# A change to a kernel

A Trainium2 kernel in raw Bass. Each change is traced through the code before it is run; then its result is given, and at the end why.

## The inputs

The reference program's inputs, by name, type and shape:

~~~text
x: float32 [16, 256, 256]
ctx_1024: float32 [16, 256, 256]
L0_attn_A_log: float32 [256, 16]
L0_attn_W_delta: float32 [256, 64]
L0_attn_W_dt: float32 [64, 256]
L0_attn_b_dt: float32 [256]
L0_attn_W_B: float32 [256, 16]
L0_attn_W_C: float32 [256, 16]
L0_attn_D: float32 [256]
L0_ffn_gate_kernel: float32 [256, 64]
L0_ffn_w0: float32 [64, 256, 512]
L0_ffn_w1: float32 [64, 256, 512]
L0_ffn_wo: float32 [64, 512, 256]
~~~

## The kernel

This version passes the check below. Parts that the changes do not touch are left out, as marked.

~~~python
from contextlib import ExitStack
import concourse.bass as bass
from concourse import mybir
ALU = mybir.AluOpType
ACT = mybir.ActivationFunctionType
AX_X = mybir.AxisListType.X
F32 = mybir.dt.float32
F16 = mybir.dt.float16
BF16 = mybir.dt.bfloat16
I32 = mybir.dt.int32
U32 = mybir.dt.uint32
P = 128
B, L, D = 16, 256, 256
N = 16
R = 64
E, F = 64, 512
DC = D // P
FC = F // P
TOK = B * L
TT = TOK // P
NP = B // 2
PT = 2 * L
PTT = PT // P
EPS = 1e-5
BIG = 1e30
DIRS = 2
ROWS = L // DIRS
SEG = 4
SW = L // SEG
LAG = 3
STEPS = ROWS + LAG * (SEG - 1)
BLK = 4
BR = ROWS // BLK
HALF = SEG * B
# ... lines 35 to 80 left out
def refined_scales(dve, nc, sem, count, mv, var, rstd, nmr):
# ... lines 82 to 88 left out
    nc.vector.tensor_scalar(t, t, -0.5, 1.5, ALU.mult, ALU.add).then_inc(sem, 1)
# ... lines 90 to 92 left out
    nc.vector.scalar_tensor_tensor(out=t, in0=mv[:, :, 0], scalar=-1.0, in1=r, op0=ALU.mult,
                                   op1=ALU.mult).then_inc(sem, 1)
# ... lines 95 to 101 stand in the diff
        two = lambda name, shape, dt=F32: [sb(f"{name}{u}", shape, dt) for u in range(2)]
        free = K.cx[:, :, :].rearrange("p t d -> p (t d)")
        pair_slot = lambda i: free[:, i * DC * PT:(i + 1) * DC * PT].rearrange("p (c t) -> p c t", c=DC)
        row_slot = lambda i: free[:, 4 * DC * PT + i * PT:4 * DC * PT + (i + 1) * PT]
        az, mz, ez, lz = (pair_slot(i) for i in range(4))
# ... lines 107 to 117 stand in the diff
        stats = sb("st_stats", [P, PTT, 6])
        stats_d = sb("st_stats_d", [P, PTT, 6])
        mv = two("st_mv", [P, PTT, 2])
        mv_d = two("st_mv_d", [P, PTT, 2])
        log = two("st_log", [P, PTT])
        log_d = two("st_log_d", [P, PTT])
        rough = two("st_rough", [P, PTT])
        rough_d = two("st_rough_d", [P, PTT])
        half = two("st_half", [P, PTT])
        half_d = two("st_half_d", [P, PTT])
# ... lines 128 to 139 stand in the diff
        h_sb = [sb(f"st_h{i}", [P, DC, PT]) for i in range(HRING)]
        hc_sb = [sb(f"st_hc{i}", [P, DC, PT]) for i in range(RING)]
        y_sb = sb("st_y", [P, DC, PT])
        cx = two("st_cx", [P, PTT, D])
        s_sb = sb("st_s", [P, PTT, D])
        ct_sb = sb("st_ct", [P, DC, PT])
        st_sb = sb("st_st", [P, DC, PT])
        sq = sb("st_sq", [P, DC, PT])
        sq2 = sq[:, 0, :]
# ... lines 149 to 152 left out
        w_ps = [ps(f"st_w{i}", [P, PT]) for i in range(2)]
        w_in, a_in, a_exp, a_ok = sem("w_in"), sem("a_in"), sem("a_exp"), sem("a_ok")
        raw, set_up, da0, diag_ok = sem("st_raw"), sem("st_set_up"), sem("st_da0"), sem("st_diag_ok")
        x_in = [sem(f"x_in{g}") for g in range(NP)]
        parts, mean_ok, logs, rough_ok, fine, scale_ok = (
            sem("st_" + x) for x in ("parts", "mean_ok", "logs", "rough_ok", "fine", "scale_ok"))
# ... lines 159 to 167 stand in the diff
        b_in = [sem(f"st_b_in{i}") for i in range(BRING)]
        c_in = [sem(f"st_c_in{i}") for i in range(CRING)]
        c_ok, u_ok, da_ok, h_ok, hc_ok, summed, y_out = (
            sem("st_" + x) for x in ("c_ok", "u_ok", "da_ok", "h_ok", "hc_ok", "summed", "y_out"))
        ctx_in = [sem(f"st_ctx_in{u}") for u in range(2)]
        y_tr, x_ok, aa_ok, s_ok = sem("st_y_tr"), sem("st_x_ok"), sem("st_aa_ok"), sem("st_s_ok")
        ct_tr, ct_ok, st_tr, st_ok = sem("st_ct_tr"), sem("st_ct_ok"), sem("st_st_tr"), sem("st_st_ok")
        sq_ok, sq2_ok, d_mm, d_ok = sem("st_sq_ok"), sem("st_sq2_ok"), sem("st_d_mm"), sem("st_d_ok")
        stored = [sem(f"st_stored{u}") for u in range(2)]
        K.wave_in = sem("wave_in")
# ... lines 178 to 180 left out
        real = lambda p: 0 <= p < NP
# ... lines 182 to 185 left out
        def _(sp):
            def load_x(p):
                sp.dma_start(K.x[:, p * PTT:(p + 1) * PTT, :],
                             K.x_dram[p * PT:(p + 1) * PT, :].rearrange("(t p) d -> p t d", p=P)).then_inc(x_in[p], 16)
            def load_ctx(p):
                if p >= 2:
                    sp.wait_ge(ct_tr, (p - 2) * 2 + 2)
                    sp.wait_ge(aa_ok, p - 1)
                sp.dma_start(cx[p % 2][:, :, :], K.ctx_dram[2 * p:2 * p + 2, :, :].rearrange("b (h p) d -> p (b h) d",
# ... lines 195 to 202 stand in the diff
                    sp.wait_ge(bc_out[p % 2], p // 2 * 16 + 16)
                if k >= BRING:
                    sp.wait_ge(u_ok, k - BRING + 1)
                sp.dma_start(b_sb[k % BRING], K.bc_dram[p, n:n + 1, :].broadcast_to([P, PT])
                             ).then_inc(b_in[k % BRING], 16)
            def load_c(k):
# ... lines 209 to 211 left out
                sp.dma_start(c_sb[k % CRING], K.bc_dram[p, N + n:N + n + 1, :].broadcast_to([P, PT])
                             ).then_inc(c_in[k % CRING], 16)
            def store_dist(p):
# ... lines 215 to 230 stand in the diff
            load_ctx(1)
            store_bc(0)
            for k in range(BRING):
# ... lines 234 to 255 stand in the diff
            nc.gpsimd.memset(K.ident[:, :], 0.0).then_inc(raw, 1)
            nc.gpsimd.memset(ones[:, :], 1.0).then_inc(raw, 1)
            nc.gpsimd.memset(eps[:, :], EPS).then_inc(raw, 1)
# ... lines 259 to 261 left out
            nc.gpsimd.memset(K.wave[:, :], 0.0).then_inc(set_up, 1)
# ... lines 263 to 269 left out
            def add_max(p):
                pool.wait_ge(soft_ok, p + 1)
                pool.wait_ge(z_ok, p * 2 + 2)
                nc.gpsimd.tensor_tensor(delta[p % 2][:, :, :], delta[p % 2][:, :, :], mz, ALU.add).then_inc(delta_ok, 1)
            def times_x(p):
                pool.wait_ge(delta_ok, p + 1)
                pool.wait_ge(xt_ok, p * 2 + 2)
                nc.gpsimd.tensor_tensor(dx[p % 2][:, :, :], delta[p % 2][:, :, :], xt[p % 2][:, :, :],
                                        ALU.mult).then_inc(dx_ok, 1)
            def times_b(k):
# ... lines 280 to 285 left out
                nc.gpsimd.tensor_tensor(u_sb[k % URING][:, :, :], dx[p % 2][:, :, :], over_chunks(b_sb[k % BRING]),
                                        ALU.mult).then_inc(u_ok, 1)
            def add_squares(p):
                pool.wait_ge(sq_ok, p + 1)
# ... lines 290 to 306 stand in the diff
                nc.vector.memset(da_ps[i][:, :], 0.0).then_inc(da0, 1)
            def mean(p):
                dve.wait_ge(x_in[p], 16)
                for t in range(PTT):
                    m = nc.vector.bn_stats(stats[:, t, :], tile(p, t))
                m.then_inc(parts, 1)
                dve.wait_ge(parts, p + 1)
# ... lines 314 to 339 stand in the diff
            def lost(p):
                dve.wait_ge(whole_ok, p + 1)
                nc.vector.scalar_tensor_tensor(out=az, in0=az, scalar=-1.0, in1=ez, op0=ALU.mult,
                                               op1=ALU.add).then_inc(lost_ok, 1)
# ... lines 344 to 351 left out
            def times_c(k):
                dve.wait_ge(h_ok, k * DC + DC)
                if k >= RING:
                    dve.wait_ge(summed, k - RING + 1)
                dve.wait_ge(c_ok, k + 1)
                nc.vector.tensor_tensor(hc_sb[k % RING][:, :, :], h_sb[k % HRING][:, :, :],
                                        over_chunks(c_ps[k % 2][:, :]), ALU.mult).then_inc(hc_ok, 1)
# ... lines 359 to 365 stand in the diff
                for t in range(PTT):
                    m = nc.vector.bn_stats(stats_d[:, t, :], tile(p, t))
                m.then_inc(parts_d, 1)
                dve.wait_ge(parts_d, p + 1)
# ... lines 370 to 411 stand in the diff
                    for dh in range(DC):
                        nc.vector.tensor_scalar(diag[:, dh, :], K.ident[:, :], d_skip[:, dh:dh + 1], None,
                                                ALU.mult).then_inc(diag_ok, 1)
# ... lines 415 to 456 stand in the diff
                act.wait_ge(mean_ok, p + 1)
                nc.scalar.activation(log[u][:, :], mv[u][:, :, 1], ACT.Ln, bias=eps[:, :]).then_inc(logs, 1)
                act.wait_ge(logs, p + 1)
                nc.scalar.activation(rough[u][:, :], log[u][:, :], ACT.Exp, scale=-0.5).then_inc(rough_ok, 1)
# ... lines 461 to 467 stand in the diff
                    m = nc.scalar.activation(xn[:, t, :], tile(p, t), ACT.Identity, bias=nmr[u][:, t:t + 1],
                                             scale=rstd[u][:, t:t + 1])
                m.then_inc(norm_ok, 1)
            def take_xt(p, h):
                act.wait_ge(xt_tr, p * 2 + h + 1)
                if p >= 2 and h == 0:
# ... lines 474 to 495 stand in the diff
                    act.wait_ge(lost_ok, p)
                nc.scalar.activation(ez, az, ACT.Exp, scale=-1.0).then_inc(ez_ok, 1)
# ... lines 498 to 502 left out
            def decay(k):
# ... lines 504 to 506 left out
                for dh in range(DC):
# ... lines 508 to 511 left out
                    nc.scalar.activation(by_batch(da_ps[dh][:, :]), by_batch(delta[p % 2][:, dh, :]), ACT.Exp,
                                         scale=a_neg[:, dh, n:n + 1]).then_inc(da_ok, 1)
# ... lines 514 to 523 left out
            def squares(p, ts):
                u = p % 2
                if 0 in ts:
                    act.wait_ge(ctx_in[u], p // 2 * 16 + 16)
                    if p >= 2:
                        act.wait_ge(d_ok, (p - 1) * 2)
                    if p >= 1:
                        act.wait_ge(st_tr, p * 2)
                for t in ts:
                    m = nc.scalar.activation(s_sb[:, t, :], cx[u][:, t, :], ACT.Square, accum_out=aa[u][:, t:t + 1])
                if PTT - 1 in ts:
                    m.then_inc(aa_ok, 1)
            def rough_scale_d(p):
                u = p % 2
                act.wait_ge(mean_d_ok, p + 1)
# ... lines 539 to 559 stand in the diff
                    act.wait_ge(d_mm, p * 2)
                nc.scalar.activation(st_sb[:, h, :], w_ps[h][:, :], ACT.Copy).then_inc(st_ok, 1)
            def square_st(p):
                act.wait_ge(st_ok, p * 2 + 2)
                if p >= 1:
                    act.wait_ge(sq2_ok, p)
                nc.scalar.activation(sq[:, :, :], st_sb[:, :, :], ACT.Square).then_inc(sq_ok, 1)
            def take_d(p, h):
                u = p % 2
                act.wait_ge(d_mm, p * 2 + h + 1)
                if h == 0:
                    act.wait_ge(aa_ok, p + 1)
                    if p >= 2:
# ... lines 573 to 579 stand in the diff
                m.then_inc(d_ok, 1)
            for p, n in slots:
                k = p * N + n
# ... lines 583 to 585 left out
                    take_c(0)
# ... lines 587 to 706 stand in the diff
            def products(p, h):
                pe.wait_ge(st_ok, p * 2 + 2)
                if h == 0:
                    pe.wait_ge(ct_ok, p * 2 + 2)
                    pe.wait_ge(sq2_ok, p + 1)
                of_batch = slice(h * L, (h + 1) * L)
# ... lines 713 to 721 stand in the diff
                if n == 0:
                    if p == 0:
                        pe.wait_ge(diag_ok, DC)
                    else:
                        pe.wait_ge(y_out, p)
                    for dh in range(DC):
                        nc.tensor.matmul(y_ps[:, dh, :], diag[:, dh, :], xt[p % 2][:, dh, :], start=True, stop=False)
                pe.wait_ge(hc_ok, k + 1)
                for dh in range(DC):
                    m = nc.tensor.matmul(y_ps[:, dh, :], K.ident[:, :], hc_sb[k % RING][:, dh, :], start=False,
# ... lines 732 to 764 stand in the diff
def wave_constants(K, pool, done):
# ... lines 766 to 780 left out
def wave(K):
    nc, sem = K.nc, K.sem
    with ExitStack() as c:
        sb = lambda name, shape, dt=F32: c.enter_context(nc.sbuf_tensor(name, shape, dt))
        r = sb("wv_r", [P, STEPS + 1 + LAG, SW + 1])
        MR, CG = 8, 4
# ... lines 787 to 815 left out
        K.code_in = sem("code_in")
# ... lines 817 to 946 left out
    nc, sem = K.nc, K.sem
    with ExitStack() as c:
        sb = lambda name, shape, dt=F32: c.enter_context(nc.sbuf_tensor(name, shape, dt))
# ... lines 950 to 967 left out
        shift = sb("tb_shift", [P, P])
# ... lines 969 to 971 left out
        raw, set_up = sem("tb_raw"), sem("tb_set_up")
# ... lines 973 to 1087 left out
def expand(K):
    nc, sem = K.nc, K.sem
    with ExitStack() as c:
        sb = lambda name, shape, dt=F32: c.enter_context(nc.sbuf_tensor(name, shape, dt))
        ps = lambda name, shape: c.enter_context(nc.psum_tensor(name, shape, F32))
# ... lines 1093 to 1099 left out
        mv = sb("ex_mv", [P, TT, 2])
        var = sb("ex_var", [P, TT])
        rstd = sb("ex_rstd", [P, TT])
        nmr = sb("ex_nmr", [P, TT])
        xn = [sb(f"ex_xn{u}", [P, 2, D]) for u in range(4)]
        xt = [sb(f"ex_xt{u}", [P, DC, L]) for u in range(2)]
# ... lines 1106 to 1116 left out
        e_mm, x_ok = sem("ex_e_mm"), sem("ex_x_ok")
# ... lines 1118 to 1120 left out
        xn_ok, t_ok, xt_ok, l_mm, l_ok = (sem("ex_" + x) for x in ("xn_ok", "t_ok", "xt_ok", "l_mm", "l_ok"))
# ... lines 1122 to 1241 left out
            def normalize(q, u4):
                b = q * 4 + u4
                act.wait_ge(t_ok, after(b - 2))
                act.wait_ge(xn_out[u4], q * 16 + 16)
                settle(act)
                for t in range(2):
                    m = nc.scalar.activation(xn[u4][:, t, :], tile(K.x, b * 2 + t), ACT.Identity,
                                             bias=nmr[:, bass.ds(b * 2 + t, 1)], scale=rstd[:, bass.ds(b * 2 + t, 1)])
                m.then_inc(xn_ok, 1)
# ... lines 1251 to 1296 left out
def route(K):
    nc, sem = K.nc, K.sem
    MG = 8
    groups = 2 * TT // MG
    with ExitStack() as c:
        sb = lambda name, shape, dt=F32: c.enter_context(nc.sbuf_tensor(name, shape, dt))
        ps = lambda name, shape: c.enter_context(nc.psum_tensor(name, shape, F32))
# ... lines 1304 to 1308 left out
        ones = sb("ro_ones", [P, P], BF16)
# ... lines 1310 to 1338 left out
        set_up, raw = sem("ro_set_up"), sem("ro_raw")
# ... lines 1340 to 1482 left out
def experts(K):
    nc, sem = K.nc, K.sem
    with ExitStack() as c:
        sb = lambda name, shape, dt=F32: c.enter_context(nc.sbuf_tensor(name, shape, dt))
        ps = lambda name, shape: c.enter_context(nc.psum_tensor(name, shape, F32))
# ... lines 1488 to 1492 left out
        xt = sb("mo_xt", [P, DC, P])
# ... lines 1494 to 1501 left out
        xt_ok = sem("mo_xt_ok")
# ... lines 1503 to 1609 left out
            def tile(g):
                for m in range(FC):
                    dve.wait_ge(silu_ok, g * FC + (m + 1))
                    dve.wait_ge(down_mm, g * FC + (m + 1))
                    nc.vector.tensor_tensor(inter[m][:, :], silu[m][:, :], h_ps[m][:, P:2 * P],
                                            ALU.mult).then_inc(inter_ok, 1)
                take_turned(g + 1)
                dve.wait_ge(down_mm, g * FC + 2 * FC)
                if not isinstance(g, int):
                    dve.wait_ge(o_out, g * 16)
                nc.vector.tensor_copy(o_sb[:, :], o_ps[:, 0:D]).then_inc(o_ok, 1)
# ... lines 1621 to 1625 left out
def combine(K):
    nc, sem = K.nc, K.sem
    RING, G = 4, 4
# ... lines 1629 to 1635 left out
        rows = lambda k, first=0: bass.ds(first + k * G * P, G * P)
# ... lines 1637 to 1666 left out
    K = Chip()
    K.nc = nc
    with ExitStack() as ctx:
        K.ctx = ctx
        sb = lambda name, shape, dt=F32: ctx.enter_context(nc.sbuf_tensor(name, shape, dt))
        K.sem = lambda name: ctx.enter_context(nc.semaphore(name))
        K.dist_dram = nc.dram_tensor("dist", (B, DIRS, ROWS, L), F32, kind="Internal").ap()
        K.bc_dram = nc.dram_tensor("bc", (NP, 2 * N, PT), F32, kind="Internal").ap()
        K.xn_dram = nc.dram_tensor("xn", (TOK, D), F32, kind="Internal").ap()
        K.outs_dram = nc.dram_tensor("outs", (2 * TOK + P, D), F32, kind="Internal").ap()
        K.x_dram = x.rearrange("b l d -> (b l) d")
        K.ctx_dram = ctx_in
        K.a_log_dram, K.w_delta_dram, K.w_dt_dram, K.b_dt_dram = a_log, w_delta, w_dt, b_dt
        K.w_b_dram, K.w_c_dram, K.d_skip_dram, K.gate_dram = w_b, w_c, d_skip, gate
        K.w0_dram, K.w1_dram, K.wo_dram = w0, w1, wo
        K.out_dram = out.rearrange("b l d -> (b l) d")
        K.x = sb("x", [P, TT, D])
        K.ident = sb("ident", [P, P])
        K.gate = sb("gate", [P, DC, E])
        K.hi = sb("hi", [P, 2, B])
        K.lo = sb("lo", [P, 2, B])
        K.entry0 = sb("entry0", [P, 1])
        K.codes = sb("codes", [P, SEG, BR, 2, SW], F16)
        K.cx = K.codes[:, :, :, :, :].rearrange("p s i a j -> p (s i a j)").bitcast(F32).rearrange(
            "p (t d) -> p t d", d=D)
        with ExitStack() as c_wave:
            K.wave = c_wave.enter_context(nc.sbuf_tensor("wave", [P, STEPS * SW], F32))
# ... lines 1694 to 1701 left out
        K.w = [[sb3(f"w0_{r}", [P, DC, F]), sb3(f"w1_{r}", [P, DC, F]), sb3(f"wo_{r}", [P, FC, D])]
               for r in range(WRING)]
        K.w_in = [K.sem(f"w_in{r}") for r in range(WRING)]
        K.top = sb3("top", [P, 2, TT])
        K.top_at = sb3("top_at", [P, 2, TT])
        K.weight = sb3("weight", [P, 2, TT])
        K.span = sb3("span", [P, E], I32)
        K.choice = sb3("choice", [P, MT + 1], I32)
        K.table = sb3("table", [P, MT + 1], I32)
# ... lines 1711 to 1733 left out
~~~

## The check

Each version is built for the chip and then run in the instruction-level simulator with its race detector on. The run must end, and the outputs must be finite and agree with the reference within bounds. A version can fail by a data race, a semaphore race, a deadlock, NaN or inf, wrong values, a read of memory that it has not written, or a refusal by the build. The simulator fills memory that was never written with NaN and refuses most reads of bytes that still belong to an earlier tile.

## Change 1, to the kernel above

~~~diff
--- before.py
+++ after.py
@@ -95,7 +95,7 @@
 def states(K):
     nc, sem = K.nc, K.sem
     BRING = CRING = 4
-    URING, HRING, RING = 3, 3, 2
+    URING, HRING, RING = 4, 3, 2
     with ExitStack() as c:
         sb = lambda name, shape, dt=F32: c.enter_context(nc.sbuf_tensor(name, shape, dt))
         ps = lambda name, shape: c.enter_context(nc.psum_tensor(name, shape, F32))
@@ -107,11 +107,10 @@
         b_sb = [row_slot(i) for i in range(BRING)]
         c_sb = [row_slot(BRING + i) for i in range(CRING)]
         a_neg = sb("st_a_neg", [P, DC, N])
-        w_delta = sb("st_w_delta", [P, DC, R])
+        w_lb = sb("st_w_lb", [P, DC, R + 2 * N])
         w_dt = sb("st_w_dt", [R, D])
         b_dt = sb("st_b_dt", [P, DC])
         d_skip = sb("st_d_skip", [P, DC])
-        w_bc = sb("st_w_bc", [P, DC, 2 * N])
         eps = sb("st_eps", [P, 1])
         diag = sb("st_diag", [P, DC, P])
         ones = sb("st_ones", [P, P])
@@ -128,12 +127,15 @@
         rstd = two("st_rstd", [P, PTT])
         rstd_d = two("st_rstd_d", [P, PTT])
         nmr = two("st_nmr", [P, PTT])
+        near = two("st_near", [P, PTT])
+        near_d = two("st_near_d", [P, PTT])
+        away = two("st_away", [P, PTT])
+        away_d = two("st_away_d", [P, PTT])
         nmr_d = two("st_nmr_d", [P, PTT])
         aa = two("st_aa", [P, PTT])
         xn = sb("st_xn", [P, PTT, D])
         xt = two("st_xt", [P, DC, PT])
-        low = sb("st_low", [R, PT])
-        bc_sb = sb("st_bc", [2 * N, PT])
+        lb = sb("st_lb", [R + 2 * N, PT])
         delta = two("st_delta", [P, DC, PT])
         dx = two("st_dx", [P, DC, PT])
         u_sb = [sb(f"st_u{i}", [P, DC, PT]) for i in range(URING)]
@@ -159,9 +161,8 @@
         parts_d, mean_d_ok, logs_d, rough_d_ok, fine_d, scale_d_ok = (
             sem("st_" + x + "_d") for x in ("parts", "mean_ok", "logs", "rough_ok", "fine", "scale_ok"))
         norm_ok, xt_tr, xt_ok = sem("st_norm_ok"), sem("st_xt_tr"), sem("st_xt_ok")
-        low_mm, low_ok = sem("st_low_mm"), sem("st_low_ok")
+        lb_mm, lb_ok = sem("st_lb_mm"), sem("st_lb_ok")
         z_mm, z_ok = sem("st_z_mm"), sem("st_z_ok")
-        bc_mm, bc_ok = sem("st_bc_mm"), sem("st_bc_ok")
         ez_ok, lz_ok, whole_ok, lost_ok = (sem("st_" + x) for x in ("ez_ok", "lz_ok", "whole_ok", "lost_ok"))
         soft_ok, delta_ok, dx_ok = sem("st_soft_ok"), sem("st_delta_ok"), sem("st_dx_ok")
         bc_out = [sem(f"st_bc_out{u}") for u in range(2)]
@@ -195,8 +196,8 @@
                                                                                           p=P)
                              ).then_inc(ctx_in[p % 2], 16)
             def store_bc(p):
-                sp.wait_ge(bc_ok, p + 1)
-                sp.dma_start(K.bc_dram[p, :, :], bc_sb[:, :]).then_inc(bc_out[p % 2], 16)
+                sp.wait_ge(lb_ok, p + 1)
+                sp.dma_start(K.bc_dram[p, :, :], lb[R:R + 2 * N, :]).then_inc(bc_out[p % 2], 16)
             def load_b(k):
                 p, n = divmod(k, N)
                 if n == 0:
@@ -215,16 +216,13 @@
                 sp.wait_ge(d_ok, p * 2 + 2)
                 sp.dma_start(K.dist_dram[2 * p:2 * p + 2, :, :, :].rearrange("b z p d -> p (b z) d"),
                              dd[p % 2][:, :, :]).then_inc(stored[p % 2], 16)
-            def load_wave(p):
-                if p == 0:
-                    sp.wait_ge(set_up, 1)
-                sp.wait_ge(stored[p % 2], p // 2 * 16 + 16)
-                for z, rows in enumerate((slice(0, ROWS), slice(None, None, -1))):
-                    for s in range(SEG):
-                        at = z * HALF + s * B + 2 * p
-                        sp.dma_start(K.wave[at:at + 2, s * LAG * SW:(s * LAG + ROWS) * SW].rearrange(
-                                         "b (i j) -> b i j", j=SW),
-                                     K.dist_dram[2 * p:2 * p + 2, z, rows, s * SW:(s + 1) * SW]).then_inc(K.wave_in, 16)
+            def load_wave(p, z, s):
+                rows = slice(None, None, -1) if z else slice(0, ROWS)
+                at = z * HALF + s * B + 2 * p
+                if z == 0 and s == 0:
+                    sp.wait_ge(stored[p % 2], p // 2 * 16 + 16)
+                sp.dma_start(K.wave[at:at + 2, s * LAG * SW:(s * LAG + ROWS) * SW].rearrange("b (i j) -> b i j", j=SW),
+                             K.dist_dram[2 * p:2 * p + 2, z, rows, s * SW:(s + 1) * SW]).then_inc(K.wave_in, 16)
             for p in range(NP):
                 load_x(p)
             load_ctx(0)
@@ -234,22 +232,24 @@
                 load_b(k)
             for k in range(2):
                 load_c(k)
+            sp.wait_ge(set_up, 1)
             for p, n in slots:
                 k = p * N + n
+                if n == 8 and real(p + 1) and p >= 0:
+                    store_bc(p + 1)
                 if real(p) and k + BRING < NP * N:
-                    if n == 11 and real(p + 1):
-                        store_bc(p + 1)
                     load_b(k + BRING)
                 if real(p) and k + 2 < NP * N:
                     load_c(k + 2)
                 if n == 13 and real(p) and real(p + 1) and p >= 1:
                     load_ctx(p + 1)
-                if n == 2 and real(p - 2):
+                if n == 1 and real(p - 2):
                     store_dist(p - 2)
-                if n == 8 and real(p - 2):
-                    load_wave(p - 2)
+                if 4 <= n < 12 and real(p - 2):
+                    load_wave(p - 2, (n - 4) // SEG, (n - 4) % SEG)
             store_dist(NP - 1)
-            load_wave(NP - 1)
+            for s in range(SEG):
+                load_wave(NP - 1, 0, s)
             sp.wait_ge(K.wave_in, 16 * DIRS * SEG * NP)
         @block.gpsimd
         def _(pool):
@@ -290,17 +290,64 @@
                 if p >= 1:
                     pool.wait_ge(d_mm, p * 2)
                 nc.gpsimd.tensor_tensor(sq2, sq[:, 0, :], sq[:, 1, :], ALU.add).then_inc(sq2_ok, 1)
+            def newton(p):
+                u = p % 2
+                pool.wait_ge(rough_ok, p + 1)
+                nc.gpsimd.tensor_tensor(half[u][:, :], rough[u][:, :], rough[u][:, :], ALU.mult).then_inc(fine, 1)
+                pool.wait_ge(mean_ok, p + 1)
+                nc.gpsimd.tensor_scalar(near[u][:, :], mv[u][:, :, 1], EPS, -0.5, ALU.add, ALU.mult).then_inc(fine, 1)
+                nc.gpsimd.tensor_scalar(away[u][:, :], mv[u][:, :, 0], -1.0, None, ALU.mult).then_inc(fine, 1)
+                pool.wait_ge(fine, p * 5 + 3)
+                nc.gpsimd.tensor_tensor(half[u][:, :], half[u][:, :], near[u][:, :], ALU.mult).then_inc(fine, 1)
+                pool.wait_ge(fine, p * 5 + 4)
+                nc.gpsimd.tensor_scalar(half[u][:, :], half[u][:, :], 1.5, None, ALU.add).then_inc(fine, 1)
+                pool.wait_ge(fine, p * 5 + 5)
+                if p >= 2:
+                    pool.wait_ge(norm_ok, (p - 1) * 2)
+                nc.gpsimd.tensor_tensor(rstd[u][:, :], half[u][:, :], rough[u][:, :], ALU.mult).then_inc(scale_ok, 1)
+            def shift(p):
+                u = p % 2
+                pool.wait_ge(scale_ok, p * 2 + 1)
+                nc.gpsimd.tensor_tensor(nmr[u][:, :], away[u][:, :], rstd[u][:, :], ALU.mult).then_inc(scale_ok, 1)
+            def newton_d(p):
+                u = p % 2
+                pool.wait_ge(rough_d_ok, p + 1)
+                nc.gpsimd.tensor_tensor(half_d[u][:, :], rough_d[u][:, :], rough_d[u][:, :],
+                                        ALU.mult).then_inc(fine_d, 1)
+                pool.wait_ge(mean_d_ok, p + 1)
+                nc.gpsimd.tensor_scalar(near_d[u][:, :], mv_d[u][:, :, 1], EPS, -0.5, ALU.add,
+                                        ALU.mult).then_inc(fine_d, 1)
+                nc.gpsimd.tensor_scalar(away_d[u][:, :], mv_d[u][:, :, 0], -1.0, None, ALU.mult).then_inc(fine_d, 1)
+                pool.wait_ge(fine_d, p * 5 + 3)
+                nc.gpsimd.tensor_tensor(half_d[u][:, :], half_d[u][:, :], near_d[u][:, :], ALU.mult).then_inc(fine_d, 1)
+                pool.wait_ge(fine_d, p * 5 + 4)
+                nc.gpsimd.tensor_scalar(half_d[u][:, :], half_d[u][:, :], 1.5, None, ALU.add).then_inc(fine_d, 1)
+                pool.wait_ge(fine_d, p * 5 + 5)
+                if p >= 2:
+                    pool.wait_ge(s_ok, (p - 1) * PTT)
+                nc.gpsimd.tensor_tensor(rstd_d[u][:, :], half_d[u][:, :], rough_d[u][:, :],
+                                        ALU.mult).then_inc(scale_d_ok, 1)
+            def shift_d(p):
+                u = p % 2
+                pool.wait_ge(scale_d_ok, p * 2 + 1)
+                nc.gpsimd.tensor_tensor(nmr_d[u][:, :], away_d[u][:, :], rstd_d[u][:, :],
+                                        ALU.mult).then_inc(scale_d_ok, 1)
             for p, n in slots:
                 if real(p):
                     times_b(p * N + n)
-                if n == 12 and real(p + 1):
+                if n == 0 and real(p + 1):
+                    newton(p + 1)
+                    shift(p + 1)
+                if n == 8 and real(p - 1):
+                    newton_d(p - 1)
+                    shift_d(p - 1)
+                if n == 15 and real(p + 1):
                     soft(p + 1)
-                if n == 13 and real(p + 1):
-                    add_max(p + 1)
-                if n == 14 and real(p + 1):
-                    times_x(p + 1)
                 if n == 15 and real(p - 1):
                     add_squares(p - 1)
+                if n == 15 and real(p + 1):
+                    add_max(p + 1)
+                    times_x(p + 1)
         @block.vector
         def _(dve):
             for i in range(DC):
@@ -314,26 +361,6 @@
                 for t in range(PTT):
                     m = nc.vector.bn_aggr(mv[p % 2][:, t, :], stats[:, t, :])
                 m.then_inc(mean_ok, 1)
-            def scale(p, i):
-                u = p % 2
-                if i == 0:
-                    dve.wait_ge(rough_ok, p + 1)
-                    nc.vector.scalar_tensor_tensor(out=half[u][:, :], in0=rough[u][:, :], scalar=-0.5,
-                                                   in1=rough[u][:, :], op0=ALU.mult, op1=ALU.mult).then_inc(fine, 1)
-                if i == 1:
-                    dve.wait_ge(fine, p * 3 + 1)
-                    nc.vector.scalar_tensor_tensor(out=half[u][:, :], in0=mv[u][:, :, 1], scalar=EPS,
-                                                   in1=half[u][:, :], op0=ALU.add, op1=ALU.mult).then_inc(fine, 1)
-                if i == 2:
-                    dve.wait_ge(fine, p * 3 + 2)
-                    if p >= 2:
-                        dve.wait_ge(norm_ok, (p - 1) * 2)
-                    nc.vector.scalar_tensor_tensor(out=rstd[u][:, :], in0=half[u][:, :], scalar=1.5,
-                                                   in1=rough[u][:, :], op0=ALU.add, op1=ALU.mult).then_inc(fine, 1)
-                if i == 3:
-                    dve.wait_ge(fine, p * 3 + 3)
-                    nc.vector.scalar_tensor_tensor(out=nmr[u][:, :], in0=mv[u][:, :, 0], scalar=-1.0,
-                                                   in1=rstd[u][:, :], op0=ALU.mult, op1=ALU.mult).then_inc(scale_ok, 1)
             def whole(p):
                 dve.wait_ge(ez_ok, p + 1)
                 nc.vector.tensor_scalar(az, ez, 1.0, -1.0, ALU.add, ALU.add).then_inc(whole_ok, 1)
@@ -359,7 +386,7 @@
             def add_y(p, h):
                 dve.wait_ge(y_tr, p * 2 + h + 1)
                 rows = K.x[:, p * PTT + h * 2:p * PTT + h * 2 + 2, :]
-                nc.vector.tensor_tensor(rows, rows, w_ps[h][:, :].rearrange("p (t d) -> p t d", d=D),
+                nc.vector.tensor_tensor(rows, rows, w_ps[1 - h][:, :].rearrange("p (t d) -> p t d", d=D),
                                         ALU.add).then_inc(x_ok, 1)
             def mean_d(p):
                 dve.wait_ge(x_ok, p * 2 + 2)
@@ -370,42 +397,8 @@
                 for t in range(PTT):
                     m = nc.vector.bn_aggr(mv_d[p % 2][:, t, :], stats_d[:, t, :])
                 m.then_inc(mean_d_ok, 1)
-            def scale_d(p, i):
-                u = p % 2
-                if i == 0:
-                    dve.wait_ge(rough_d_ok, p + 1)
-                    nc.vector.scalar_tensor_tensor(out=half_d[u][:, :], in0=rough_d[u][:, :], scalar=-0.5,
-                                                   in1=rough_d[u][:, :], op0=ALU.mult, op1=ALU.mult
-                                                   ).then_inc(fine_d, 1)
-                if i == 1:
-                    dve.wait_ge(fine_d, p * 3 + 1)
-                    nc.vector.scalar_tensor_tensor(out=half_d[u][:, :], in0=mv_d[u][:, :, 1], scalar=EPS,
-                                                   in1=half_d[u][:, :], op0=ALU.add, op1=ALU.mult).then_inc(fine_d, 1)
-                if i == 2:
-                    dve.wait_ge(fine_d, p * 3 + 2)
-                    if p >= 2:
-                        dve.wait_ge(s_ok, (p - 1) * 2)
-                    nc.vector.scalar_tensor_tensor(out=rstd_d[u][:, :], in0=half_d[u][:, :], scalar=1.5,
-                                                   in1=rough_d[u][:, :], op0=ALU.add, op1=ALU.mult).then_inc(fine_d, 1)
-                if i == 3:
-                    dve.wait_ge(fine_d, p * 3 + 3)
-                    nc.vector.scalar_tensor_tensor(out=nmr_d[u][:, :], in0=mv_d[u][:, :, 0], scalar=-1.0,
-                                                   in1=rstd_d[u][:, :], op0=ALU.mult, op1=ALU.mult
-                                                   ).then_inc(scale_d_ok, 1)
             for p, n in slots:
                 k = p * N + n
-                if n == 5 and real(p - 1):
-                    mean_d(p - 1)
-                if n == 7 and real(p - 1):
-                    scale_d(p - 1, 0)
-                if n == 8 and real(p - 1):
-                    scale_d(p - 1, 3)
-                if n == 11 and real(p + 2):
-                    mean(p + 2)
-                if n == 13 and real(p + 2):
-                    scale(p + 2, 0)
-                if n == 14 and real(p + 2):
-                    scale(p + 2, 3)
                 if (p, n) == (-1, 15):
                     dve.wait_ge(raw, 4)
                     dve.wait_ge(w_in, 16 * 7)
@@ -415,42 +408,36 @@
                     scans(0)
                 if real(p) and k + 1 < NP * N:
                     scans(k + 1)
-                if n == 7 and real(p - 1):
-                    scale_d(p - 1, 1)
-                if n == 13 and real(p + 2):
-                    scale(p + 2, 1)
-                if n == 3 and real(p - 1):
-                    add_y(p - 1, 0)
-                if n == 4 and real(p - 1):
-                    add_y(p - 1, 1)
-                if n == 9 and real(p + 1):
-                    whole(p + 1)
                 if real(p):
                     times_c(k)
-                if n == 7 and real(p - 1):
-                    scale_d(p - 1, 2)
+                if n == 2 and real(p - 1):
+                    add_y(p - 1, 0)
+                    add_y(p - 1, 1)
+                if n == 3 and real(p - 1):
+                    mean_d(p - 1)
+                if n == 11 and real(p + 1):
+                    whole(p + 1)
+                if n == 12 and real(p + 1):
+                    lost(p + 1)
                 if n == 13 and real(p + 2):
-                    scale(p + 2, 2)
-                if n == 10 and real(p + 1):
-                    lost(p + 1)
+                    mean(p + 2)
         @block.scalar
         def _(act):
             act.dma_start(a_neg[:, :, :], K.a_log_dram.rearrange("(c p) n -> p c n", p=P)).then_inc(a_in, 16)
-            act.dma_start(w_delta[:, :, :], K.w_delta_dram.rearrange("(c p) r -> p c r", p=P)).then_inc(w_in, 16)
+            act.dma_start(w_lb[:, :, 0:R], K.w_delta_dram.rearrange("(c p) r -> p c r", p=P)).then_inc(w_in, 16)
             act.dma_start(w_dt[:, :], K.w_dt_dram).then_inc(w_in, 16)
             act.dma_start(b_dt[:, :], K.b_dt_dram.rearrange("(c p) -> p c", p=P),
                           allow_slow_non_contiguous=True).then_inc(w_in, 16)
             act.dma_start(d_skip[:, :], K.d_skip_dram.rearrange("(c p) -> p c", p=P),
                           allow_slow_non_contiguous=True).then_inc(w_in, 16)
-            act.dma_start(w_bc[:, :, 0:N], K.w_b_dram.rearrange("(c p) n -> p c n", p=P)).then_inc(w_in, 16)
-            act.dma_start(w_bc[:, :, N:2 * N], K.w_c_dram.rearrange("(c p) n -> p c n", p=P)).then_inc(w_in, 16)
+            act.dma_start(w_lb[:, :, R:R + N], K.w_b_dram.rearrange("(c p) n -> p c n", p=P)).then_inc(w_in, 16)
+            act.dma_start(w_lb[:, :, R + N:R + 2 * N], K.w_c_dram.rearrange("(c p) n -> p c n", p=P)).then_inc(w_in, 16)
             act.dma_start(K.gate[:, :, :], K.gate_dram.rearrange("(c p) e -> p c e", p=P)).then_inc(w_in, 16)
             nc.scalar.preload_act_table_set("natural_log_exp_and_others")
             act.wait_ge(a_in, 16)
             nc.scalar.activation(a_neg[:, :, :], a_neg[:, :, :], ACT.Exp).then_inc(a_exp, 1)
             act.wait_ge(a_exp, 1)
             nc.scalar.activation(a_neg[:, :, :], a_neg[:, :, :], ACT.Copy, scale=-1.0).then_inc(a_ok, 1)
-            act.wait_ge(w_in, 16 * 7)
             act.wait_ge(raw, 4)
             def rough_scale(p):
                 u = p % 2
@@ -461,7 +448,7 @@
             def normalize(p, j):
                 u = p % 2
                 if j == 0:
-                    act.wait_ge(scale_ok, p + 1)
+                    act.wait_ge(scale_ok, p * 2 + 2)
                     if p >= 1:
                         act.wait_ge(xt_tr, p * 2)
                 for t in range(2 * j, 2 * j + 2):
@@ -474,22 +461,20 @@
                     act.wait_ge(summed, (p - 2) * N + 1)
                     act.wait_ge(dx_ok, p - 1)
                 nc.scalar.activation(xt[p % 2][:, h, :], w_ps[h][:, :], ACT.Copy).then_inc(xt_ok, 1)
-            def take_low(p):
-                act.wait_ge(low_mm, p + 1)
+            def take_lb(p):
+                act.wait_ge(lb_mm, p + 1)
                 if p >= 1:
                     act.wait_ge(z_mm, p * 2)
-                nc.scalar.activation(low[:, :], w_ps[0][0:R, :], ACT.Copy).then_inc(low_ok, 1)
+                    act.wait_ge(bc_out[(p - 1) % 2], (p + 1) // 2 * 16)
+                nc.scalar.activation(lb[:, :], w_ps[0][0:R + 2 * N, :], ACT.Copy).then_inc(lb_ok, 1)
             def take_z(p, h):
+                if p == 0 and h == 0:
+                    act.wait_ge(w_in, 16 * 7)
                 act.wait_ge(z_mm, p * 2 + h + 1)
                 if p >= 1 and h == 0:
                     act.wait_ge(delta_ok, p)
-                nc.scalar.activation(az[:, h, :], w_ps[1 - h][:, :], ACT.Abs, bias=b_dt[:, h:h + 1])
-                nc.scalar.activation(mz[:, h, :], w_ps[1 - h][:, :], ACT.Relu, bias=b_dt[:, h:h + 1]).then_inc(z_ok, 1)
-            def take_bc(p):
-                act.wait_ge(bc_mm, p + 1)
-                if p >= 1:
-                    act.wait_ge(bc_out[(p - 1) % 2], (p + 1) // 2 * 16)
-                nc.scalar.activation(bc_sb[:, :], w_ps[1][0:2 * N, :], ACT.Copy).then_inc(bc_ok, 1)
+                nc.scalar.activation(az[:, h, :], w_ps[h][:, :], ACT.Abs, bias=b_dt[:, h:h + 1])
+                nc.scalar.activation(mz[:, h, :], w_ps[h][:, :], ACT.Relu, bias=b_dt[:, h:h + 1]).then_inc(z_ok, 1)
             def exp_z(p):
                 act.wait_ge(z_ok, p * 2 + 2)
                 if p >= 1:
@@ -539,21 +524,21 @@
                 nc.scalar.activation(log_d[u][:, :], mv_d[u][:, :, 1], ACT.Ln, bias=eps[:, :]).then_inc(logs_d, 1)
                 act.wait_ge(logs_d, p + 1)
                 nc.scalar.activation(rough_d[u][:, :], log_d[u][:, :], ACT.Exp, scale=-0.5).then_inc(rough_d_ok, 1)
-            def normalize_d(p, j):
+            def normalize_d(p, ts):
                 u = p % 2
-                if j == 0:
-                    act.wait_ge(scale_d_ok, p + 1)
+                act.wait_ge(aa_ok, p + 1)
+                if 0 in ts:
+                    act.wait_ge(scale_d_ok, p * 2 + 2)
                     if p >= 1:
                         act.wait_ge(st_tr, p * 2)
-                for t in range(2 * j, 2 * j + 2):
-                    m = nc.scalar.activation(s_sb[:, t, :], tile(p, t), ACT.Identity, bias=nmr_d[u][:, t:t + 1],
-                                             scale=rstd_d[u][:, t:t + 1])
-                m.then_inc(s_ok, 1)
+                for t in ts:
+                    nc.scalar.activation(s_sb[:, t, :], tile(p, t), ACT.Identity, bias=nmr_d[u][:, t:t + 1],
+                                         scale=rstd_d[u][:, t:t + 1]).then_inc(s_ok, 1)
             def take_ct(p, h):
                 act.wait_ge(ct_tr, p * 2 + h + 1)
                 if p >= 1 and h == 0:
                     act.wait_ge(d_mm, p * 2)
-                nc.scalar.activation(ct_sb[:, h, :], w_ps[h][:, :], ACT.Copy, scale=-2.0).then_inc(ct_ok, 1)
+                nc.scalar.activation(ct_sb[:, h, :], w_ps[1 - h][:, :], ACT.Copy, scale=-2.0).then_inc(ct_ok, 1)
             def take_st(p, h):
                 act.wait_ge(st_tr, p * 2 + h + 1)
                 if p >= 1 and h == 0:
@@ -573,7 +558,7 @@
                         act.wait_ge(stored[u], p // 2 * 16)
                 for t in range(2 * h, 2 * h + 2):
                     at = slice(t % 2 * L, (t % 2 + 1) * L)
-                    row = w_ps[h][:, at]
+                    row = w_ps[1 - h][:, at]
                     if t % DIRS == 1:
                         row = row[:, ::-1]
                     m = nc.scalar.activation(dd[u][:, t, :], row, ACT.Relu, bias=aa[u][:, t:t + 1])
@@ -587,120 +572,132 @@
                 if real(p) and k + 1 < NP * N:
                     decay(k + 1)
                     take_c(k + 1)
+                a, d = real(p + 1), real(p - 1)
                 if n == 0:
-                    if real(p - 1):
+                    if d:
                         take_y(p - 1)
-                    if real(p + 1):
-                        take_xt(p + 1, 0)
-                if n == 1 and real(p + 1):
+                    if real(p - 2):
+                        take_d(p - 2, 1)
+                if n == 1 and a:
+                    normalize(p + 1, 0)
+                if n == 2 and a:
+                    normalize(p + 1, 1)
+                if n == 3 and d:
+                    squares(p - 1, (0, 1))
+                if n == 4 and a:
+                    take_xt(p + 1, 0)
                     take_xt(p + 1, 1)
-                if n == 2 and real(p - 1):
-                    squares(p - 1, (0, 1))
-                if n == 3 and real(p - 1):
-                    squares(p - 1, (2, 3))
-                if n == 4 and real(p + 1):
-                    take_low(p + 1)
-                if n == 5 and real(p + 1):
-                    take_z(p + 1, 0)
+                if n == 5 and d:
+                    rough_scale_d(p - 1)
+                    squares(p - 1, (2,))
                 if n == 6:
-                    if real(p - 1):
-                        rough_scale_d(p - 1)
-                    if real(p + 1):
+                    if a:
+                        take_lb(p + 1)
+                    if d:
+                        take_ct(p - 1, 0)
+                        squares(p - 1, (3,))
+                if n == 7:
+                    if d:
+                        normalize_d(p - 1, (0, 1))
+                if n == 8:
+                    if a:
+                        take_z(p + 1, 0)
+                    if d:
+                        normalize_d(p - 1, (2,))
+                if n == 9:
+                    if a:
                         take_z(p + 1, 1)
-                if n == 7 and real(p + 1):
-                    exp_z(p + 1)
-                    take_bc(p + 1)
-                if n == 8:
-                    if real(p + 1):
+                    if d:
+                        normalize_d(p - 1, (3,))
+                if n == 10:
+                    if a:
+                        exp_z(p + 1)
+                if n == 11:
+                    if a:
                         log_z(p + 1)
-                    if real(p - 1):
-                        take_ct(p - 1, 0)
-                if n == 9 and real(p - 1):
-                    take_ct(p - 1, 1)
-                    normalize_d(p - 1, 0)
-                if n == 10 and real(p - 1):
-                    normalize_d(p - 1, 1)
-                if n == 11 and real(p - 1):
-                    take_st(p - 1, 0)
-                if n == 12:
-                    if real(p + 2):
-                        rough_scale(p + 2)
-                    if real(p - 1):
-                        take_st(p - 1, 1)
-                        square_st(p - 1)
-                if n == 14:
-                    if real(p - 1):
-                        take_d(p - 1, 0)
-                    if real(p + 2):
-                        normalize(p + 2, 0)
-                if n == 15:
-                    if real(p - 1):
-                        take_d(p - 1, 1)
-                    if real(p + 2):
-                        normalize(p + 2, 1)
+                    if d:
+                        take_st(p - 1, 0)
+                if n == 12 and d:
+                    take_st(p - 1, 1)
+                    square_st(p - 1)
+                if n == 13:
+                    if d:
+                        take_ct(p - 1, 1)
+                if n == 14 and real(p + 2):
+                    rough_scale(p + 2)
+                if n == 15 and d:
+                    take_d(p - 1, 0)
+            p = NP - 1
+            act.wait_ge(set_up, 1)
+            act.wait_ge(stored[p % 2], p // 2 * 16 + 16)
+            for s in range(SEG):
+                at = HALF + s * B + 2 * p
+                act.dma_start(K.wave[at:at + 2, s * LAG * SW:(s * LAG + ROWS) * SW].rearrange("b (i j) -> b i j", j=SW),
+                              K.dist_dram[2 * p:2 * p + 2, 1, slice(None, None, -1), s * SW:(s + 1) * SW]
+                              ).then_inc(K.wave_in, 16)
         @block.tensor
         def _(pe):
             pe.wait_ge(raw, 4)
-            pe.wait_ge(w_in, 16 * 7)
+            def turn_y(p, h):
+                if h == 0:
+                    pe.wait_ge(y_out, p + 1)
+                if p >= 1:
+                    pe.wait_ge(d_ok, (p - 1) * 2 + h + 1)
+                else:
+                    pe.wait_ge(z_ok, 4)
+                for t in range(2 * h, 2 * h + 2):
+                    for c_ in range(DC):
+                        m = nc.tensor.transpose(w_ps[1 - h][:, t % 2 * D + c_ * P:t % 2 * D + (c_ + 1) * P],
+                                                y_sb[:, c_, t * P:(t + 1) * P], K.ident[:, :])
+                m.then_inc(y_tr, 1)
             def turn_x(p, h):
                 if h == 0:
                     pe.wait_ge(norm_ok, p * 2 + 2)
-                if p >= 3:
-                    pe.wait_ge(d_ok, (p - 3) * 2 + 1 + h)
-                elif p >= 1:
-                    pe.wait_ge(bc_ok if h else z_ok, p if h else p * 2)
+                if p >= 2:
+                    pe.wait_ge(x_ok, (p - 2) * 2 + 2 - h)
+                elif p == 1:
+                    pe.wait_ge(z_ok, h + 1)
                 for t in range(PTT):
                     m = nc.tensor.transpose(w_ps[h][:, t * P:(t + 1) * P], xn[:, t, h * P:(h + 1) * P],
                                             K.ident[:, :])
                 m.then_inc(xt_tr, 1)
-            def turn_y(p, h):
-                if h == 0:
-                    pe.wait_ge(y_out, p + 1)
-                if p + 2 < NP:
-                    pe.wait_ge(xt_ok, (p + 2) * 2 + h + 1)
-                else:
-                    pe.wait_ge(d_ok, p * 2 - 1 + h)
-                for t in range(2 * h, 2 * h + 2):
-                    for c_ in range(DC):
-                        m = nc.tensor.transpose(w_ps[h][:, t % 2 * D + c_ * P:t % 2 * D + (c_ + 1) * P],
-                                                y_sb[:, c_, t * P:(t + 1) * P], K.ident[:, :])
-                m.then_inc(y_tr, 1)
             def low_rank(p):
+                if p == 0:
+                    pe.wait_ge(w_in, 16 * 7)
                 pe.wait_ge(xt_ok, p * 2 + 2)
-                if p >= 2:
-                    pe.wait_ge(x_ok, (p - 2) * 2 + 1)
                 for c_ in range(DC):
-                    m = nc.tensor.matmul(w_ps[0][0:R, :], w_delta[:, c_, :], xt[p % 2][:, c_, :], start=(c_ == 0),
+                    m = nc.tensor.matmul(w_ps[0][0:R + 2 * N, :], w_lb[:, c_, :], xt[p % 2][:, c_, :], start=(c_ == 0),
                                          stop=(c_ == DC - 1))
-                m.then_inc(low_mm, 1)
+                m.then_inc(lb_mm, 1)
             def steps(p, h):
                 if h == 0:
-                    pe.wait_ge(low_ok, p + 1)
-                    if p >= 2:
-                        pe.wait_ge(x_ok, (p - 2) * 2 + 2)
-                nc.tensor.matmul(w_ps[1 - h][:, :], w_dt[:, h * P:(h + 1) * P], low[:, :], start=True,
+                    pe.wait_ge(lb_ok, p + 1)
+                elif p >= 2:
+                    pe.wait_ge(ct_ok, (p - 2) * 2 + 1)
+                nc.tensor.matmul(w_ps[h][:, :], w_dt[:, h * P:(h + 1) * P], lb[0:R, :], start=True,
                                  stop=True).then_inc(z_mm, 1)
-            def b_and_c(p):
-                pe.wait_ge(z_ok, p * 2 + 1)
-                for c_ in range(DC):
-                    m = nc.tensor.matmul(w_ps[1][0:2 * N, :], w_bc[:, c_, :], xt[p % 2][:, c_, :], start=(c_ == 0),
-                                         stop=(c_ == DC - 1))
-                m.then_inc(bc_mm, 1)
             def turn_ctx(p, h):
                 if h == 0:
                     pe.wait_ge(ctx_in[p % 2], p // 2 * 16 + 16)
-                if p + 2 < NP:
-                    pe.wait_ge(bc_ok if h else z_ok, p + 3 if h else (p + 2) * 2 + 2)
+                    if p + 2 < NP:
+                        pe.wait_ge(xt_ok, (p + 2) * 2 + 2)
+                    else:
+                        pe.wait_ge(x_ok, p * 2 + 1)
                 else:
-                    pe.wait_ge(x_ok, p * 2 + h + 1)
+                    pe.wait_ge(st_ok, p * 2 + 1)
                 for t in range(PTT):
-                    m = nc.tensor.transpose(w_ps[h][:, t * P:(t + 1) * P], cx[p % 2][:, t, h * P:(h + 1) * P],
+                    m = nc.tensor.transpose(w_ps[1 - h][:, t * P:(t + 1) * P], cx[p % 2][:, t, h * P:(h + 1) * P],
                                             K.ident[:, :])
                 m.then_inc(ct_tr, 1)
             def turn_s(p, h):
                 if h == 0:
-                    pe.wait_ge(s_ok, p * 2 + 2)
-                pe.wait_ge(ct_ok, p * 2 + h + 1)
+                    pe.wait_ge(s_ok, p * PTT + PTT)
+                if p + 2 < NP:
+                    pe.wait_ge(z_ok, (p + 2) * 2 + h + 1)
+                elif h:
+                    pe.wait_ge(ct_ok, p * 2 + 1)
+                else:
+                    pe.wait_ge(x_ok, p * 2 + 2)
                 for t in range(PTT):
                     m = nc.tensor.transpose(w_ps[h][:, t * P:(t + 1) * P], s_sb[:, t, h * P:(h + 1) * P], K.ident[:, :])
                 m.then_inc(st_tr, 1)
@@ -713,9 +710,9 @@
                 for t in range(2 * h, 2 * h + 2):
                     at = slice(t % 2 * L, (t % 2 + 1) * L)
                     for c_ in range(DC):
-                        nc.tensor.matmul(w_ps[h][:, at], ct_sb[:, c_, t * P:(t + 1) * P], st_sb[:, c_, of_batch],
+                        nc.tensor.matmul(w_ps[1 - h][:, at], ct_sb[:, c_, t * P:(t + 1) * P], st_sb[:, c_, of_batch],
                                          start=(c_ == 0), stop=False)
-                    m = nc.tensor.matmul(w_ps[h][:, at], ones[:, :], sq2[:, of_batch], start=False, stop=True)
+                    m = nc.tensor.matmul(w_ps[1 - h][:, at], ones[:, :], sq2[:, of_batch], start=False, stop=True)
                 m.then_inc(d_mm, 1)
             def total(k):
                 p, n = divmod(k, N)
@@ -732,33 +729,30 @@
                                          stop=(n == N - 1))
                 m.then_inc(summed, 1)
             for p, n in slots:
-                if n == 0 and real(p + 1):
+                a, d = real(p + 1), real(p - 1)
+                if n == 1 and d:
+                    turn_y(p - 1, 0)
+                    turn_y(p - 1, 1)
+                if n == 3 and a:
                     turn_x(p + 1, 0)
-                if n == 1 and real(p + 1):
                     turn_x(p + 1, 1)
-                if n == 2 and real(p - 1):
-                    turn_y(p - 1, 0)
-                if n == 3 and real(p - 1):
-                    turn_y(p - 1, 1)
-                if n == 4 and real(p + 1):
-                    low_rank(p + 1)
-                if n == 5 and real(p + 1):
+                if n == 5:
+                    if a:
+                        low_rank(p + 1)
+                    if d:
+                        turn_ctx(p - 1, 0)
+                if n == 7 and a:
                     steps(p + 1, 0)
-                if n == 6 and real(p + 1):
                     steps(p + 1, 1)
-                if n == 7 and real(p + 1):
-                    b_and_c(p + 1)
-                if n == 8 and real(p - 1):
-                    turn_ctx(p - 1, 0)
-                if n == 9 and real(p - 1):
+                if n == 10 and d:
+                    turn_s(p - 1, 0)
+                if n == 11 and d:
+                    turn_s(p - 1, 1)
+                if n == 12 and d:
                     turn_ctx(p - 1, 1)
-                if n == 11 and real(p - 1):
-                    turn_s(p - 1, 0)
-                if n == 12 and real(p - 1):
-                    turn_s(p - 1, 1)
-                if n == 14 and real(p - 1):
+                if n == 14 and d:
                     products(p - 1, 0)
-                if n == 15 and real(p - 1):
+                if n == 15 and d:
                     products(p - 1, 1)
                 if real(p):
                     total(p * N + n)
~~~

### Trace

1. Hunks in order.
 - `URING` 3 to 4: one more `st_u` tile.
 - `w_delta` and `w_bc` merge into `w_lb` [P, DC, 96]; `low` and `bc_sb` merge into `lb` [96, 512]; `near`, `away` and their `_d` twins are new.
 - `low_mm`, `low_ok`, `bc_mm` and `bc_ok` become `lb_mm`, `lb_ok`.
 - SP: `store_bc` reads `lb[R:R+2*N]`, now at n 8; `load_wave` becomes one DMA per (z, s) at n 4 to 11; `store_dist` moves to n 1; the tail loads only z=0.
 - Pool: `newton`, `shift` and `_d` forms appear; `soft`, `add_max`, `times_x` all sit at n 15.
 - DVE: `scale` and `scale_d` go; `add_y` reads `w_ps[1 - h]`; slots move.
 - ACT: `take_lb`, per-tile `normalize_d`, swapped banks, a new schedule, and four DMAs after the loop.
 - PE: swapped banks, new bank waits, a new schedule.

2. Merged projection. `w_ps[0][0:R + 2 * N, :]` spans 96 partitions and 512 fp32 columns, one bank. `lb[0:R, :]` and `w_dt` both start at partition 0 with 64 rows. The three DMAs into `w_lb` cover columns 0:64, 64:80 and 80:96, and PE waits `w_in` for 16*7 before `low_rank(0)`; seven DMAs increment it. Can `take_lb` overwrite data in use? It waits `z_mm` for p*2 and `bc_out[(p - 1) % 2]` for (p+1)//2*16. For p=3 that is slot 0 at 32, which stores 0 and 2 give. Both readers are covered.

3. Newton arithmetic. `half` = rough², `near` = -0.5(var+EPS), product, plus 1.5, times rough; `nmr` = -mean·rstd. This is the old formula. `fine` gains exactly five per pair, so waits 5p+3, 5p+4, 5p+5 match. All operands are SBUF fp32, so the Trainium skill's ban on PSUM for GpSimd is not touched.

4. Buffers of the moved work. `mv[u]` is now read on Pool: may `mean(p+2)` overwrite it first? `mean(p+2)` is at slot (p, 13); `newton(p)` is at (p-1, 15 slots earlier in Pool order), where Pool waits `fine` before going on to the pair's `times_b`. DVE must have consumed those `u_ok` products in its scans (the scan body is left out, but it takes `u_sb`). `rough[u]` is rewritten only after ACT's `normalize(p)` waited `scale_ok` for 2p+2. `rstd` waits `norm_ok` (p-1)*2; `rstd_d` waits `s_ok` (p-1)*PTT, matching one increment per tile.

5. Bank order for a middle slot p=4 (a: pair 5, d: pair 3).
 - Bank 0: `turn_y(3,1)`, `turn_x(5,0)`, `low_rank(5)`, `steps(5,0)`, `turn_s(3,0)`, `turn_ctx(3,1)`, `products(3,1)`.
 - Bank 1: `turn_y(3,0)`, `turn_x(5,1)`, `turn_ctx(3,0)`, `steps(5,1)`, `turn_s(3,1)`, `products(3,0)`.
 - Bank 0 waits: `d_ok` 6 (`take_d(2,1)`), `x_ok` 8, `xt_ok` 12, `lb_ok` 6, `z_ok` 11, `st_ok` 7, `ct_ok` 8.
 - Bank 1 waits: `d_ok` 5, `x_ok` 7, `xt_ok` 12, `ct_ok` 7, `z_ok` 12, `st_ok` 8.
 Every overwrite waits for the previous reader. First trips: `turn_y(0)` waits `z_ok` 4, the readers of `steps(1)`; `turn_x(1,h)` waits `z_ok` h+1. Last slot p=8: `turn_ctx(7,0)` waits `x_ok` 15, `turn_s(7,0)` waits `x_ok` 16, `turn_s(7,1)` waits `ct_ok` 15. No bank conflict remains.

6. Cycles inside a slot. ACT n 0 `take_y` feeds PE n 1, DVE n 2 `add_y`, PE n 3 `turn_x`, ACT n 4. PE n 5 feeds ACT n 6 (`take_lb`, then `take_ct(...,0)`), which frees bank 1 for `steps(...,1)` at PE n 7, read at ACT n 9. `s_ok` completes at n 9 for PE n 10. PE n 14 waits `sq2_ok`, given by Pool at n 15: Pool needs `lost_ok` through `soft` (DVE n 12) and `sq_ok` (ACT n 12), neither behind PE n 14. DVE's `times_c(14)` needs only `summed` 13, already given by earlier slots. No cycle in a middle trip.

7. Does every pair get both `take_d` halves? SP requires
 `sp.wait_ge(d_ok, p * 2 + 2)`
 in `store_dist`. The old loop gave both halves in slot p+1, with `real(p - 1)`. The new loop gives half 0 at n 15 of slot p+1, and half 1 by
 `if real(p - 2): take_d(p - 2, 1)`
 at n 0, which is slot p+2. For pair 0 that is (2, 0); for pair 6 it is (8, 0); for pair 7 it must be (9, 0), that is p = NP+1.

8. Does `slots` contain (9, 0)? Its definition is left out and not altered by the diff. The printed users bound it. SP's loop calls `store_dist(p - 2)` at n 1 and `load_wave(p - 2, ...)` at n 4 to 11 whenever `real(p - 2)`, and then separately runs `store_dist(NP - 1)` and the last pair's z=0 loads after the loop. The old code had the same split with n 2 and n 8. A p=9 row in `slots` would store and load pair 7 twice and push `wave_in` above `16 * DIRS * SEG * NP`. Everything pair 7 formerly needed, to `take_d(p - 1, 1)` at n 15, ended at (8, 15). So the lines indicate an end at p=8; only an odd lone slot (9, 0) would escape.

9. Is the missing half issued after the loop? ACT's tail is `p = NP - 1`, `act.wait_ge(set_up, 1)`, then `act.wait_ge(stored[p % 2], p // 2 * 16 + 16)` and four DMAs. No `take_d(NP - 1, 1)` stands there. Hence `d_ok` ends at 15: seven full pairs give 14 and `take_d(7, 0)` gives 15. SP's `store_dist(7)` waits for 16 and never issues. `stored[1]` gets 16 from pairs 1, 3, 5, so it stops at 48, and ACT waits for 7//2*16+16 = 64. SP and ACT both stand still. PE finishes `products(7, 1)`, whose result is never read.

10. Remaining places. SP waits `set_up` before its slots and ACT before its tail DMAs, so the wave memset precedes them. z=1 for the last pair is loaded by ACT and z=0 by SP, eight loads as counted. SBUF grows by one 4 KiB tile less the 2 KiB of the merged `low`/`bc_sb` plus tiny tiles; the total cannot be formed.

11. Weighing. The bank chain, the merged buffer and the Pool Newton step close. The one fault found is the last pair's second distance half, moved to a slot that the loop very probably lacks and not repeated in the tail. It would hold on every schedule: the run is forecast to stop with SP waiting for `d_ok` 16 and ACT for `stored[1]` 64. The doubt left is the unseen `slots` line.

Verdict before the run: it deadlocks (chance of passing: 17 in 100).

### Result

The version deadlocked.

~~~text
DeadlockException: Deadlock detected!
simulate(): machine quiescent with 5 timeline(s) still parked — deadlock:
  The program has branches, so an instruction said to be still to come may never run.
  Core 0: SP is stuck at I-687 (DMACopy, kernel.py:217): st_d_ok (Sem172) is 15 and must be >= 16. Everything found on this core that adds to it has run; ACT I-4452 (Activation, kernel.py:564) is the last in program order.
  Core 0: ACT is stuck at I-4455 (DMACopy, kernel.py:635): st_stored1 (Sem174) is 48 and must be >= 64. SP I-687 (DMACopy, kernel.py:217) would add 16, but SP is stuck at it.
  Core 0: PL is stuck at I-5417 (EventSemaphore, just before kernel.py:822): barrier_Pool_Activation_PE_DVE_SP_gather (Sem96) is 2 and must be >= 4. PE I-7036 (Drain, just after kernel.py:937) would add 1, but comes 285 instructions after I-5411, where PE is stuck; 25 more instructions would add to it.
  Core 0: DVE is stuck at I-5413 (EventSemaphore, just before kernel.py:852): barrier_Pool_Activation_PE_DVE_SP_release (Sem97) is 0 and must be >= 1. PL I-5418 (EventSemaphore, just before kernel.py:822) would add 4, but comes 1 instruction after I-5417, where PL is stuck; 6 more instructions would add to it.
  Core 0: PE is stuck at I-5411 (EventSemaphore, just before kernel.py:930): barrier_Pool_Activation_PE_DVE_SP_release (Sem97) is 0 and must be >= 1. PL I-5418 (EventSemaphore, just before kernel.py:822) would add 4, but comes 1 instruction after I-5417, where PL is stuck; 6 more instructions would add to it.
~~~

## Trying a fix

Steps 7 to 9 found it: SP's I-687 reads `st_d_ok` at 15 against 16, and ACT's I-4455 reads `st_stored1` at 48 against 64. The repair must give ACT `take_d(NP - 1, 1)` after the loop, before its wait on `stored`.

~~~diff
--- before.py
+++ after.py
@@ -629,4 +629,5 @@
                     take_d(p - 1, 0)
             p = NP - 1
+            take_d(p, 1)
             act.wait_ge(set_up, 1)
             act.wait_ge(stored[p % 2], p // 2 * 16 + 16)
~~~

`take_d(7, 1)` waits for `d_mm` 16, which `products(7, 1)` gives, and raises `d_ok` to 16. SP can then store pair 7 and raise `stored[1]` to 64, which frees the tail DMAs on SP and ACT. Together they bring `wave_in` to its full 64 DMAs. The call adds no buffer. What remains open is the end of the phase, which the stop hid: the wave loads split over two queues, and the values themselves. Chance of passing: 88 in 100.

The patched version passed the check.

The run confirms that the one missing call was what stopped the phase; it says nothing of a chip, where the patched version was not run. The patch cures the fault: `take_d(p, 1)` adds the missing reader of the last half and no extra order. It gives up no part of the change. The printed code shows no other place to mend. No run tested the change's other hunks alone, so none is proven by itself.

## Why change 1 failed

A wait for at least a count can pass only if the program issues enough increments. That rule comes from the code and the message. Before the change, both halves of a pair were taken under `real(p - 1)`, at n 14 and n 15, so slot p = 8 still served pair 7. A chip would hang as well (not run), since the increment is missing from the program; the Trainium skill's page on debugging hangs lists an unsatisfiable set of semaphore waits as a cause.

The trace in hindsight. Steps 7 to 9 decided it, and their counts hold.

Step 4 is false in "(p-1, 15 slots earlier in Pool order)": `newton(p)` is called at (p-1, 0), 29 slots before `mean(p+2)` at (p, 13). The ordering it argues for stands.

Step 8 inferred the end of `slots` from printed users; the deadlock and the patched version bear that out. Step 4 leaned on the left-out scan body, and step 6 on the left-out body of `soft`. The patched version settles those doubts for the check only.

To carry over. When a software-pipelined stage is moved one slot later, count its increments for the last item through the loop's end, and check that the code after the loop issues whatever the final slot no longer reaches.
